# A change to a kernel

A Trainium2 kernel in Tile. Each change is traced through the code before it is run; then its result is given, and at the end why.

## The inputs

From the reference program:

~~~python
kernel_name = 'mk_cond_seq_d2_seqx_r4_11c476'
~~~

The reference program's inputs, by name, type and shape:

~~~text
x: float32 [64, 64, 256]
cond_1024: float32 [64, 256]
mask_BxSxSx11_ik0: int32 [64, 64, 64, 11]
L0_cond_W_self: float32 [256, 512]
L0_cond_b_self: float32 [256]
L0_cond_w_bias: float32 [11]
L0_cond_b_bias: float32 []
L0_cond_Wq: float32 [2, 256, 256]
L0_cond_bq: float32 [2, 256]
L0_cond_Wk: float32 [2, 256, 256]
L0_cond_bk: float32 [2, 256]
L0_cond_Wout: float32 [2, 16, 16, 256]
L0_cond_bout: float32 [2, 256]
L1_cond_Wqkv: float32 [256, 768]
L1_cond_bqkv: float32 [768]
L1_cond_Wproj: float32 [256, 256]
L1_cond_bproj: float32 [256]
L1_cond_W1: float32 [256, 1024]
L1_cond_b1: float32 [1024]
L1_cond_W2: float32 [1024, 256]
L1_cond_b2: float32 [256]
L1_cond_Wt: float32 [256, 1536]
L1_cond_bt: float32 [1536]
L1_cond_g1: float32 [256]
L1_cond_be1: float32 [256]
L1_cond_g2: float32 [256]
L1_cond_be2: float32 [256]
~~~

## The kernel

This version passes the check below.

~~~python
from contextlib import ExitStack
import concourse.bass as bass
import concourse.tile as tile
from concourse import mybir
from concourse.bass import ds, ts
from concourse.masks import make_identity
from concourse._compat import with_exitstack
F32 = mybir.dt.float32
I32 = mybir.dt.int32
AF = mybir.ActivationFunctionType
ALU = mybir.AluOpType
AX = mybir.AxisListType
PSUM = bass.MemoryType.PSUM
DRAM = bass.MemoryType.DRAM
P = 128
B, N, D = 64, 64, 256
H, HD = 16, 16
M = 20
L = 11
MLP = 1024
GB = 8
GT = GB * N
NG = B // GB
NT = GT // P
NEG = -9000000000000000.0
EPS = 1e-5
SCALE = 0.25
_COLS = [
    ("b_self", 2), ("bq0", 2), ("bq1", 2), ("bk0", 2), ("bk1", 2),
    ("bq", 2), ("bk", 2), ("bv", 2), ("bproj", 2), ("b1", 8), ("b2", 2), ("bt", 12),
    ("g1", 2), ("be1", 2), ("g2", 2), ("be2", 2),
]
COL = {}
NCOL = 0
for _n, _c in _COLS:
    COL[_n] = NCOL
    NCOL += _c
@with_exitstack
def graph_attention_then_dit_block(
    ctx: ExitStack,
    tc: tile.TileContext,
    x: bass.AP,
    x_t: bass.AP,
    cond: bass.AP,
    adj: bass.AP,
    adj_t: bass.AP,
    vecs: bass.AP,
    w_self: bass.AP,
    w_bias: bass.AP,
    b_bias: bass.AP,
    wq: bass.AP,
    wk: bass.AP,
    wout: bass.AP,
    bout: bass.AP,
    wqkv: bass.AP,
    wproj: bass.AP,
    w1: bass.AP,
    w2: bass.AP,
    wt: bass.AP,
    out: bass.AP,
):
    nc = tc.nc
    ctx.enter_context(tc.manual_schedule())
    const = ctx.enter_context(tc.tile_pool(name="const", bufs=1))
    wpool = ctx.enter_context(tc.tile_pool(name="weights", bufs=1))
    gp = ctx.enter_context(tc.tile_pool(name="group", bufs=1))
    two = ctx.enter_context(tc.tile_pool(name="two", bufs=2))
    small = ctx.enter_context(tc.tile_pool(name="small", bufs=2))
    dram = ctx.enter_context(tc.tile_pool(name="scratch", bufs=2, space=DRAM))
    ps = ctx.enter_context(tc.tile_pool(name="ps", bufs=1, space=PSUM))
    def unit(name):
        return gp.tile([P, 512], F32, tag="u", name=name, bufs=8)
    turn = [0]
    ring = [4]
    def bank(name):
        turn[0] = (turn[0] + 1) % ring[0]
        return ps.tile([P, 512], F32, tag=f"s{turn[0]}", name=name)
    def pair(which, name):
        return ps.tile([P, 2, 512], F32, tag=which, name=name)
    class Group:
        pass
    groups = [Group() for _ in range(NG)]
    def load_x(g):
        G = groups[g]
        G.x = two.tile([P, NT, D], F32, tag="x_g", name="x_g")
        nc.sync.dma_start(G.x, x[ts(g, GT), :].rearrange("(j p) f -> p j f", p=P))
    def load_xT(g):
        G = groups[g]
        G.xT = gp.tile([P, 2, GT], F32, tag="xT", name="xT")
        nc.sync.dma_start(G.xT, x_t[:, ts(g, GT)].rearrange("(c p) t -> p c t", p=P))
    def load_adj(g):
        G = groups[g]
        G.adj = []
        for src in (adj[ts(g, GT), 0 : M * L], adj_t[ts(g, GT), :]):
            a_d = two.tile([P, NT, M * L], I32, tag="a_d", name="a_d")
            nc.sync.dma_start(a_d, src.rearrange("(j p) c -> p j c", p=P))
            G.adj.append(a_d)
    def load_w(name, src, k, n, eng):
        t = wpool.tile([P, k, n], F32, tag=name, name=name)
        eng.dma_start(t, src.rearrange("(k p) n -> p k n", p=P))
        return t
    load_x(0)
    w_self_sb = load_w("w_self", w_self[0:D], 2, D, nc.scalar)
    vec = const.tile([P, NCOL], F32, name="vec")
    nc.scalar.dma_start(vec, vecs)
    cond_sb = unit("cond_sb")
    nc.sync.dma_start(cond_sb[0:B, 0:D], cond)
    w_self_q = unit("w_self_q").rearrange("p (k n) -> p k n", k=2)
    nc.sync.dma_start(w_self_q, w_self[D : 2 * D].rearrange("(k p) n -> p k n", p=P))
    load_xT(0)
    load_adj(0)
    wb = const.tile([P, L], F32, name="wb")
    nc.gpsimd.dma_start(wb, w_bias.partition_broadcast(P))
    bb = const.tile([P, 1], F32, name="bb")
    nc.gpsimd.dma_start(bb, b_bias.partition_broadcast(P))
    bout_sb = const.tile([4 * M, 2 * D], F32, name="bout_sb")
    nc.gpsimd.dma_start(bout_sb, bout.partition_broadcast(4 * M))
    wk_sb = [load_w(f"wk{d}", wk[d], 2, D, nc.scalar) for d in range(2)]
    wq_sb = [load_w(f"wq{d}", wq[d], 2, D, nc.scalar) for d in range(2)]
    wout_sb = load_w("wout", wout, 2, 2 * D, nc.scalar)
    def col(name, c):
        return vec[:, COL[name] + c : COL[name] + c + 1]
    ident = const.tile([P, P], F32, name="ident")
    make_identity(nc, ident)
    hmask = const.tile([P, 8], F32, name="hmask")
    nc.gpsimd.memset(hmask, SCALE)
    nc.gpsimd.affine_select(
        out=hmask, in_=hmask, pattern=[[-HD, 8]], compare_op=ALU.is_ge, fill=0.0, base=0, channel_multiplier=1
    )
    nc.gpsimd.affine_select(
        out=hmask, in_=hmask, pattern=[[HD, 8]], compare_op=ALU.is_ge, fill=0.0, base=HD - 1, channel_multiplier=-1
    )
    hmask4 = const.tile([P, 4], F32, name="hmask4")
    nc.gpsimd.tensor_tensor(hmask4, hmask[:, 0:4], hmask[:, 4:8], ALU.add)
    mhalf = const.tile([P, 2], F32, name="mhalf")
    nc.gpsimd.memset(mhalf, -0.5)
    vblk = const.tile([6 * M, GB, 3, 6 * HD], F32, name="vblk")
    nc.gpsimd.memset(vblk, 0.0)
    v1 = [const.tile([P, 2, 2, 8, 2, HD], F32, name=f"v1_{i}") for i in range(2)]
    for t in v1:
        nc.gpsimd.memset(t, 0.0)
    siluT = const.tile([P, 2, B], F32, name="siluT")
    qwT = const.tile([P, 2, B], F32, name="qwT")
    gate = const.tile([P, 4, B], F32, name="gate")
    amp1 = const.tile([P, 2, B], F32, name="amp1")
    off1 = const.tile([P, 2, B], F32, name="off1")
    amp2 = const.tile([P, 2, B], F32, name="amp2")
    off2 = const.tile([P, 2, B], F32, name="off2")
    def conditioning_of_self():
        pc = bank("pc")
        for c in range(2):
            nc.tensor.transpose(pc[:, ts(c, B)], cond_sb[0:B, ts(c, P)], ident[0:B, 0:B])
        condT = unit("condT")[:, 0 : 2 * B].rearrange("p (c b) -> p c b", c=2)
        nc.vector.tensor_copy(condT, pc[:, 0 : 2 * B].rearrange("p (c b) -> p c b", c=2))
        nc.scalar.activation(siluT, condT, AF.Silu)
        pq = bank("pqw")
        for c in range(2):
            for k in range(2):
                nc.tensor.matmul(
                    pq[:, ts(c, B)], w_self_q[:, k, ts(c, P)], condT[:, k, :], start=(k == 0), stop=(k == 1)
                )
        nc.vector.tensor_copy(qwT, pq[:, 0 : 2 * B].rearrange("p (c b) -> p c b", c=2))
    tp_of = {}
    def time_projection(t):
        wt_sb = unit("wt_sb").rearrange("p (k n) -> p k n", k=2)
        nc.sync.dma_start(wt_sb, wt[:, ts(t, 2 * P)].rearrange("(k p) n -> p k n", p=P))
        pt = bank("pt")
        for c in range(2):
            for k in range(2):
                nc.tensor.matmul(pt[:, ts(c, B)], wt_sb[:, k, ts(c, P)], siluT[:, k, :], start=(k == 0), stop=(k == 1))
        if t % 3 == 2:
            dst = gate[:, ts(t // 3, 2), :]
        else:
            dst = unit("tp")[:, 0 : 2 * B].rearrange("p (c b) -> p c b", c=2)
        c0 = COL["bt"] + 2 * t
        nc.vector.tensor_tensor(
            dst, pt[:, 0 : 2 * B].rearrange("p (c b) -> p c b", c=2),
            vec[:, c0 : c0 + 2].unsqueeze(2).to_broadcast([P, 2, B]), ALU.add,
        )
        tp_of[t] = dst
        if t % 3 == 1:
            amp, off, g_, be_ = ((amp1, off1, "g1", "be1"), (amp2, off2, "g2", "be2"))[t // 3]
            shift, scale = tp_of[t - 1], tp_of[t]
            for c in range(2):
                nc.vector.tensor_scalar(amp[:, c, :], scale[:, c, :], 1.0, col(g_, c), ALU.add, ALU.mult)
                nc.vector.tensor_scalar(off[:, c, :], scale[:, c, :], 1.0, col(be_, c), ALU.add, ALU.mult)
                nc.vector.tensor_tensor(off[:, c, :], off[:, c, :], shift[:, c, :], ALU.add)
    def nonzero_rows(g):
        G = groups[g]
        rs = small.tile([P, NT], F32, tag="rs", name="rs", bufs=1)
        nc.vector.tensor_reduce(rs, G.x, AX.X, ALU.add)
        nz = small.tile([P, NT], F32, tag="nz", name="nz", bufs=1)
        nc.vector.tensor_scalar(nz, rs, 0.0, None, ALU.not_equal)
        nzd = dram.tile([GT], F32, tag="nzd", name="nzd")
        nc.sync.dma_start(nzd.rearrange("(j p) -> p j", p=P), nz)
        G.nzb = gp.tile([P, GT], F32, tag="nzb", name="nzb")
        nc.sync.dma_start(G.nzb, nzd.partition_broadcast(P))
    def self_features(g, c):
        G = groups[g]
        if c == 0:
            G.sfT = two.tile([P, 2, GT], F32, tag="sfT", name="sfT")
            G.kv = gp.tile([P, 2, GB * M], F32, tag="kv", name="kv")
        tq = gp.tile([P, GT], F32, tag="tq", name="tq")
        nc.gpsimd.tensor_tensor(
            tq.rearrange("p (b n) -> p b n", n=N), G.nzb.rearrange("p (b n) -> p b n", n=N),
            qwT[:, c, ts(g, GB)].unsqueeze(2).to_broadcast([P, GB, N]), ALU.mult,
        )
        pf = bank("pf")
        for k in range(2):
            nc.tensor.matmul(pf, w_self_sb[:, k, ts(c, P)], G.xT[:, k, :], start=(k == 0), stop=(k == 1))
        nc.vector.scalar_tensor_tensor(G.sfT[:, c, :], pf, col("b_self", c), tq, ALU.add, ALU.add)
        nc.gpsimd.tensor_copy(
            G.kv[:, c, :].rearrange("p (b m) -> p b m", m=M),
            G.sfT[:, c, :].rearrange("p (b n) -> p b n", n=N)[:, :, 0:M],
        )
    def mask_step(g, i):
        G = groups[g]
        rows = NT * M
        d, what = divmod(i, 3)
        if i == 0:
            G.cnt = small.tile([P, 2 * rows], F32, tag="cnt", name="cnt", bufs=1)
            G.vb = small.tile([P, 2 * rows], F32, tag="vb", name="vb", bufs=1)
        a3 = G.adj[d].rearrange("p j (m l) -> p (j m) l", l=L) if d < 2 else None
        if d < 2 and what == 0:
            nc.vector.tensor_reduce(G.cnt[:, ts(d, rows)], a3, AX.X, ALU.add)
        elif d < 2 and what == 1:
            nc.vector.tensor_tensor(a3.bitcast(F32), a3, wb.unsqueeze(1).to_broadcast([P, rows, L]), ALU.mult)
        elif d < 2:
            nc.vector.tensor_reduce(G.vb[:, ts(d, rows)], a3.bitcast(F32), AX.X, ALU.add)
        else:
            G.keep = small.tile([P, 2, NT, M], F32, tag="keep", name="keep")
            keep_f = G.keep.rearrange("p d j m -> p (d j m)")
            nc.vector.tensor_scalar(keep_f, G.cnt, 0.0, None, ALU.is_gt)
            G.term = small.tile([P, 2, NT, M], F32, tag="term", name="term")
            term_f = G.term.rearrange("p d j m -> p (d j m)")
            nc.vector.tensor_scalar(term_f, keep_f, -1.0, -NEG, ALU.add, ALU.mult)
            nc.vector.scalar_tensor_tensor(term_f, G.vb, bb, term_f, ALU.add, ALU.add)
    def graph_v(g, h2):
        G = groups[g]
        if h2 == 0:
            G.vd = dram.tile([GB * M, 2 * D], F32, tag="vd", name="vd")
        pv = bank("pv")
        for k in range(2):
            nc.tensor.matmul(
                pv[0 : 4 * M, :], G.kv[:, k, ts(h2, 4 * M)], wout_sb[:, k, :], start=(k == 0), stop=(k == 1)
            )
        v_sb = small.tile([4 * M, 2 * D], F32, tag="v_sb", name="v_sb", bufs=1)
        nc.vector.tensor_tensor(v_sb, pv[0 : 4 * M, :], bout_sb, ALU.add)
        nc.sync.dma_start(G.vd[ts(h2, 4 * M), :], v_sb)
    def graph_v_spread(g):
        src = groups[g].vd.rearrange("(b m) (d f) -> d m b f", m=M, d=2)
        for r in range(3):
            n = (6 if r == 0 else 5) * HD
            first = 0 if r == 0 else (6 + 5 * (r - 1)) * HD
            for d in range(2):
                nc.sync.dma_start(vblk[ds((2 * r + d) * M, M), :, r, 0:n], src[d][:, :, ds(first, n)])
    def graph_k(g, d):
        G = groups[g]
        if d == 0:
            G.kT = gp.tile([P, NT, 2, 2, 2 * M], F32, tag="kT", name="kT")
        pk = bank("pk")
        for c in range(2):
            for k in range(2):
                nc.tensor.matmul(
                    pk[:, ts(c, GB * M)], wk_sb[d][:, k, ts(c, P)], G.kv[:, k, :], start=(k == 0), stop=(k == 1)
                )
        for c in range(2):
            nc.scalar.activation(
                G.kT[:, :, d, c, :], pk[:, ts(c, GB * M)].rearrange("p (j r) -> p j r", j=NT), AF.Identity,
                bias=col(f"bk{d}", c),
            )
    def graph_q(g, d, c):
        G = groups[g]
        if d == 0 and c == 0:
            G.qT = gp.tile([P, 2, 2, GT], F32, tag="qT", name="qT")
        pq = bank("pqT")
        for k in range(2):
            nc.tensor.matmul(pq, wq_sb[d][:, k, ts(c, P)], G.sfT[:, k, :], start=(k == 0), stop=(k == 1))
        nc.scalar.activation(G.qT[:, d, c, :], pq, AF.Identity, bias=col(f"bq{d}", c))
    class Tile:
        pass
    def graph_keys(g, j):
        G = groups[g]
        G.kblk = getattr(G, "kblk", {})
        kblk = G.kblk[j] = two.tile([P, 2, 2, 2, 4 * M], F32, tag="kblk", name="kblk")
        nc.gpsimd.tensor_tensor(
            kblk.rearrange("p d c s (h m) -> p (d c s) h m", h=4),
            G.kT[:, j].rearrange("p d c (s m) -> p (d c s) m", s=2).unsqueeze(2).to_broadcast([P, 8, 4, M]),
            hmask4.unsqueeze(1).unsqueeze(3).to_broadcast([P, 8, 4, M]), ALU.mult,
        )
    def graph_scores(g, j, which):
        G = groups[g]
        t = Tile()
        t.g, t.j = g, j
        t.pa = pair(which, "pa")
        kblk = G.kblk[j]
        for d in range(2):
            for c in range(2):
                for r in range(2):
                    for s in range(2):
                        nc.tensor.matmul(
                            t.pa[ts(s, N), r, ds((2 * d + c) * 4 * M, 4 * M)],
                            G.qT[ts(r, 64), d, c, ds(j * P + s * N, N)],
                            kblk[ts(r, 64), d, c, s, :], start=True, stop=True,
                        )
        return t
    def graph_masked(t):
        G, j = groups[t.g], t.j
        t.w = two.tile([P, H, 2, M], F32, tag="w", name="w")
        for d in range(2):
            nc.vector.tensor_tensor(
                t.w[:, :, d, :].rearrange("p (r h) m -> p r h m", r=2),
                t.pa[:, :, ts(d, 8 * M)].rearrange("p r (h m) -> p r h m", h=8),
                G.keep[:, d, j, :].unsqueeze(1).unsqueeze(1).to_broadcast([P, 2, 8, M]), ALU.mult,
            )
        nc.gpsimd.tensor_tensor(t.w, t.w, G.term[:, :, j, :].unsqueeze(1).to_broadcast([P, H, 2, M]), ALU.add)
    def graph_exp(t):
        wf = t.w.rearrange("p h d m -> p (h d) m")
        mx = small.tile([P, 2 * H], F32, tag="mx", name="mx")
        nc.vector.tensor_reduce(mx, wf, AX.X, ALU.max)
        nc.vector.tensor_tensor(wf, wf, mx.unsqueeze(2).to_broadcast([P, 2 * H, M]), ALU.subtract)
        nc.scalar.activation(wf, wf, AF.Exp)
    def graph_normal(t):
        wf = t.w.rearrange("p h d m -> p (h d) m")
        sm = small.tile([P, 2 * H], F32, tag="sm", name="sm")
        nc.vector.tensor_reduce(sm, wf, AX.X, ALU.add)
        nc.vector.reciprocal(sm, sm)
        nc.gpsimd.tensor_tensor(wf, wf, sm.unsqueeze(2).to_broadcast([P, 2 * H, M]), ALU.mult)
    def graph_turned(t):
        wT = t.wT = gp.tile([6 * M, 6, P], F32, tag="wT", name="wT")
        pa, pb = bank("pwa"), bank("pwb")
        for i in range(6):
            nh = 3 if i < 5 else 1
            nc.tensor.transpose(
                (pa if i < 4 else pb)[0 : 2 * nh * M, ts(i % 4, P)],
                t.w[:, ds(3 * i, nh)].rearrange("p h d m -> p (h d m)"), ident,
            )
        nc.scalar.copy(wT[:, 0:4, :], pa[0 : 6 * M, :].rearrange("p (i t) -> p i t", i=4))
        nc.scalar.copy(wT[:, 4, :], pb[0 : 6 * M, 0:P])
        nc.scalar.copy(wT[0 : 2 * M, 5, :], pb[0 : 2 * M, ts(1, P)])
    def graph_output(t, po):
        G, j, wT = groups[t.g], t.j, t.wT
        for c in range(2):
            nc.tensor.matmul(
                po[:, ts(c, P)], G.sfT[:, c, ts(j, P)], ident, start=(c == 0), stop=False, skip_group_check=True
            )
        for i in range(6):
            nh = 3 if i < 5 else 1
            for s in range(2):
                nc.tensor.matmul(
                    po[ts(s, N), ds(i * 3 * HD, nh * HD)], wT[0 : 2 * nh * M, i, ts(s, N)],
                    vblk[0 : 2 * nh * M, 2 * j + s, 0:nh, ts(i, HD)],
                    start=False, stop=(i == 5), skip_group_check=True,
                )
        if j == 0:
            G.x1 = two.tile([P, NT, D], F32, tag="x1", name="x1")
        nc.vector.scalar_tensor_tensor(G.x1[:, j, :], po[:, 0:D], 0.0, G.x[:, j, :], ALU.max, ALU.add)
    def norm_stats(key, xs, j):
        if j % 2 == 0:
            key.mv = getattr(key, "mv", {})
            key.mv[j // 2] = small.tile([P, 2, 2], F32, tag="mv", name="mv", bufs=3)
        st = small.tile([P, 6], F32, tag="st", name="st")
        nc.vector.bn_stats(st, xs[:, j, :])
        nc.vector.bn_aggr(key.mv[j // 2][:, j % 2, :], st)
    def norm_rstd(key, j2):
        key.rstd = small.tile([P, 2], F32, tag="rstd", name="rstd")
        nc.vector.tensor_scalar(key.rstd, key.mv[j2][:, :, 1], EPS, None, ALU.add)
        nc.gpsimd.tensor_tensor(key.rstd, key.rstd, mhalf, ALU.pow)
    def normed(key, xs, j2):
        key.xn = two.tile([P, 2, D], F32, tag="xn", name="xn")
        for i in range(2):
            nc.vector.tensor_scalar(
                key.xn[:, i, :], xs[:, 2 * j2 + i, :], key.mv[j2][:, i, 0:1], key.rstd[:, i : i + 1],
                ALU.subtract, ALU.mult,
            )
    def modulated(key, hT, j2, amp, off, g):
        pt = bank("phT")
        for c in range(2):
            for i in range(2):
                nc.tensor.transpose(pt[:, ds((2 * c + i) * P, P)], key.xn[:, i, ts(c, P)], ident)
        h4 = hT[:, :, ts(j2, 2 * P)].rearrange("p c (b n) -> p c b n", n=N)
        b4 = ds(g * GB + 4 * j2, 4)
        nc.vector.tensor_tensor(
            h4, pt.rearrange("p (c b n) -> p c b n", c=2, n=N),
            amp[:, :, b4].unsqueeze(3).to_broadcast([P, 2, 4, N]), ALU.mult,
        )
        nc.gpsimd.tensor_tensor(h4, h4, off[:, :, b4].unsqueeze(3).to_broadcast([P, 2, 4, N]), ALU.add)
    def new_hT(name):
        return gp.tile([P, 2, GT], F32, tag=name, name=name)
    def block_qk(g, i, c):
        G = groups[g]
        if i == 1 and c == 0:
            G.qk = gp.tile([P, 2, 2, GT], F32, tag="qk", name="qk")
        pp = bank("pqk")
        for k in range(2):
            nc.tensor.matmul(pp, wqkv_sb[:, k, ds(i * D + c * P, P)], G.hT[:, k, :], start=(k == 0), stop=(k == 1))
        nc.scalar.activation(G.qk[:, i, c, :], pp, AF.Identity, bias=col("bk" if i else "bq", c))
    def block_v(g, j2):
        pv = bank("pv1")
        for t in range(2):
            for k in range(2):
                nc.tensor.matmul(
                    pv[:, ts(t, D)], groups[g].hT[:, k, ts(2 * j2 + t, P)], wqkv_sb[:, k, 2 * D : 3 * D],
                    start=(k == 0), stop=(k == 1),
                )
        pv5 = pv.rearrange("p (t i r e) -> p t i r e", t=2, i=8, r=2)
        for r in range(2):
            nc.scalar.copy(v1[j2][ts(r, N), :, 0, :, r, :], pv5[0:N, :, :, r, :])
            nc.vector.tensor_copy(v1[j2][ts(r, N), :, 1, :, r, :], pv5[N:P, :, :, r, :])
    def block_keys(g, j):
        G = groups[g]
        G.kb = getattr(G, "kb", {})
        kb = G.kb[j] = two.tile([P, 2, 2, 4 * N], F32, tag="kb", name="kb")
        for c in range(2):
            nc.gpsimd.tensor_tensor(
                kb[:, c].rearrange("p s (h m) -> p s h m", h=4),
                G.qk[:, 1, c, ts(j, P)].rearrange("p (s m) -> p s m", s=2).unsqueeze(2).to_broadcast([P, 2, 4, N]),
                hmask4.unsqueeze(1).unsqueeze(3).to_broadcast([P, 2, 4, N]), ALU.mult,
            )
    def block_scores(g, j):
        G = groups[g]
        t = Tile()
        t.g, t.j = g, j
        t.pa = pair("pe", "psc")
        for c in range(2):
            for r in range(2):
                for s in range(2):
                    nc.tensor.matmul(
                        t.pa[ts(s, N), r, ts(c, 4 * N)], G.qk[ts(r, 64), 0, c, ds(j * P + s * N, N)],
                        G.kb[j][ts(r, 64), c, s, :], start=True, stop=True,
                    )
        return t
    def block_exp(t):
        pa3 = t.pa.rearrange("p r (h m) -> p (r h) m", m=N)
        mx = small.tile([P, H], F32, tag="mx1", name="mx1")
        nc.vector.tensor_reduce(mx, pa3, AX.X, ALU.max)
        t.pr = two.tile([P, H, N], F32, tag="pr", name="pr")
        nc.vector.tensor_tensor(t.pr, pa3, mx.unsqueeze(2).to_broadcast([P, H, N]), ALU.subtract)
        nc.scalar.activation(t.pr, t.pr, AF.Exp)
    def block_normal(t):
        sm = small.tile([P, H], F32, tag="sm1", name="sm1")
        nc.vector.tensor_reduce(sm, t.pr, AX.X, ALU.add)
        nc.vector.reciprocal(sm, sm)
        nc.gpsimd.tensor_tensor(t.pr, t.pr, sm.unsqueeze(2).to_broadcast([P, H, N]), ALU.mult)
    def block_turned(t):
        t.pT = gp.tile([P, 8, P], F32, tag="pT", name="pT")
        for q4 in range(2):
            pt = bank("ppT")
            for i in range(4):
                nc.tensor.transpose(
                    pt[:, ts(i, P)], t.pr[:, ts(q4 * 4 + i, 2), :].rearrange("p h m -> p (h m)"), ident
                )
            nc.scalar.copy(t.pT[:, ts(q4, 4), :], pt.rearrange("p (i t) -> p i t", i=4))
    def block_attended(t, pa):
        G, j = groups[t.g], t.j
        for c in range(2):
            for s in range(2):
                for i in range(4):
                    nc.tensor.matmul(
                        pa[ts(i, 32), ds(c * P + s * N, N)],
                        v1[j // 2][:, j % 2, s, 4 * c + i].rearrange("p r e -> p (r e)"),
                        t.pT[:, 4 * c + i, ts(s, N)], start=True, stop=True,
                        tile_position=(0, 32 * i),
                    )
        if j == 0:
            G.aoT = gp.tile([P, 2, GT], F32, tag="aoT", name="aoT")
        nc.vector.tensor_tensor(
            G.aoT[:, :, ts(j, P)], pa[:, 0 : 2 * P].rearrange("p (c t) -> p c t", c=2),
            vec[:, COL["bv"] : COL["bv"] + 2].unsqueeze(2).to_broadcast([P, 2, P]), ALU.add,
        )
    def gated(dst, py, bname, which, g, c):
        nc.vector.scalar_tensor_tensor(
            dst.rearrange("p (b n) -> p b n", n=N), py.rearrange("p (b n) -> p b n", n=N),
            col(bname, c), gate[:, 2 * which + c, ts(g, GB)].unsqueeze(2).to_broadcast([P, GB, N]),
            ALU.add, ALU.mult,
        )
    def block_proj(g, c):
        G = groups[g]
        py = bank("pproj")
        for k in range(2):
            nc.tensor.matmul(py, wproj_sb[:, k, ts(c, P)], G.aoT[:, k, :], start=(k == 0), stop=(k == 1))
        if c == 0:
            G.yT = []
        G.yT.append(unit("yT"))
        gated(G.yT[c], py, "bproj", 0, g, c)
    def residual(yT, dst, res, j2):
        pt = bank("pyT")
        for jj in range(2):
            for c in range(2):
                nc.tensor.transpose(pt[:, ds(jj * D + c * P, P)], yT[c][:, ts(2 * j2 + jj, P)], ident)
        nc.vector.tensor_tensor(
            dst[:, ts(j2, 2), :], pt.rearrange("p (j f) -> p j f", j=2), res[:, ts(j2, 2), :], ALU.add
        )
    def mlp_up(g, m, ps_of):
        G = groups[g]
        if m == 0:
            G.u = []
        pu = ps_of()
        for k in range(2):
            nc.tensor.matmul(pu, w1_sb[:, k, ts(m, P)], G.h2T[:, k, :], start=(k == 0), stop=(k == 1))
        G.u.append(unit("u"))
        nc.scalar.activation(G.u[m], pu, AF.Gelu, bias=col("b1", m))
    def mlp_down(g, c, ms):
        G = groups[g]
        for m in ms:
            if m == 0:
                G.py = ps.tile([P, 512], F32, tag="s3", name="py")
            nc.tensor.matmul(G.py, w2_sb[:, m, ts(c, P)], G.u[m], start=(m == 0), stop=(m == 7))
        if ms[-1] == 7:
            if c == 0:
                y = gp.tile([P, 2, GT], F32, tag="h2T", name="y2T")
                G.y2T = [y[:, i, :] for i in range(2)]
            gated(G.y2T[c], G.py, "b2", 1, g, c)
    def mlp_out(g, j2):
        G = groups[g]
        residual(G.y2T, G.x2, G.x2, j2)
        if j2 == 1:
            nc.sync.dma_start(out[ts(g, GT), :].rearrange("(j p) f -> p j f", p=P), G.x2)
    def none():
        pass
    def slot(g, j, before, fill, beside):
        ring[0] = 3
        turn[0] %= 3
        e_on, c_on = 0 <= g < NG, g + 1 < NG
        E = block_scores(g, j) if e_on else None
        C = graph_scores(g + 1, j, "pc") if c_on else None
        Eb, Cb = before
        fill(0)
        if j + 1 < NT:
            if e_on:
                block_keys(g, j + 1)
            if c_on:
                graph_keys(g + 1, j + 1)
        if E:
            block_exp(E)
        if C:
            graph_masked(C)
        if Eb:
            block_turned(Eb)
        fill(1)
        if Cb:
            graph_turned(Cb)
        if E:
            block_normal(E)
        beside(0)
        fill(2)
        if C:
            graph_exp(C)
        if Eb or Cb:
            pp = pair("pe", "pao")
        if Eb:
            block_attended(Eb, pp[:, 0])
        fill(3)
        if Cb:
            graph_output(Cb, pp[:, 1])
            norm_stats(groups[g + 1], groups[g + 1].x1, j - 1)
        if C:
            graph_normal(C)
        beside(1)
        fill(4)
        return E, C
    def boundary(g, before, first=False):
        Eb, Cb = before
        ring[0] = 4
        e_on, c_on, a_on, m_on = 0 <= g < NG, g + 1 < NG, g + 2 < NG, g - 2 >= 0
        G = groups[g] if e_on else None
        if c_on:
            graph_v(g + 1, 0)
            graph_v(g + 1, 1)
        if m_on:
            mlp_out(g - 2, 0)
            mlp_out(g - 2, 1)
        if c_on:
            graph_k(g + 1, 0)
            graph_k(g + 1, 1)
            graph_keys(g + 1, 0)
        if Eb:
            block_turned(Eb)
        if Cb:
            graph_turned(Cb)
        if c_on:
            graph_q(g + 1, 0, 0)
        if Eb or Cb:
            pp = pair("pe", "pao")
        if Eb:
            block_attended(Eb, pp[:, 0])
        if Cb:
            graph_output(Cb, pp[:, 1])
            norm_stats(G, G.x1, 3)
            norm_rstd(G, 1)
        if c_on:
            graph_v_spread(g + 1)
            graph_q(g + 1, 0, 1)
        if a_on:
            load_x(g + 2)
            load_adj(g + 2)
            load_xT(g + 2)
        if Eb:
            block_proj(g - 1, 0)
        if Cb:
            normed(G, G.x1, 1)
        if Eb:
            block_proj(g - 1, 1)
        if Cb:
            modulated(G, G.hT, 1, amp1, off1, g)
        if c_on:
            graph_q(g + 1, 1, 0)
        K = [Tile(), Tile()]
        if Eb:
            A = groups[g - 1]
            A.x2 = two.tile([P, NT, D], F32, tag="x2", name="x2")
            for j2 in range(2):
                residual(A.yT, A.x2, A.x1, j2)
                for i in range(2):
                    norm_stats(K[j2], A.x2, 2 * j2 + i)
                norm_rstd(K[j2], j2)
        if e_on:
            block_qk(g, 1, 0)
            block_qk(g, 1, 1)
            block_keys(g, 0)
        if Eb:
            for j2 in range(2):
                normed(K[j2], A.x2, j2)
        if e_on:
            block_qk(g, 0, 0)
        if Eb:
            A.h2T = new_hT("h2T")
            modulated(K[0], A.h2T, 0, amp2, off2, g - 1)
        if e_on:
            block_qk(g, 0, 1)
        if Eb:
            modulated(K[1], A.h2T, 1, amp2, off2, g - 1)
        if c_on:
            graph_q(g + 1, 1, 1)
    def period(g):
        m_on, a_on, e_on = g - 1 >= 0, g + 2 < NG, 0 <= g < NG
        banks = {}
        def up(m):
            if m_on:
                mlp_up(g - 1, m, lambda: bank("pu"))
        def up_pair(m, r):
            if m_on:
                if r == 0:
                    banks["p"] = pair("pc", "pu2")
                mlp_up(g - 1, m, lambda: banks["p"][:, r])
        def down(c, *ms):
            if m_on:
                mlp_down(g - 1, c, ms)
        def a_self(c):
            if a_on:
                self_features(g + 2, c)
        def vals(j2):
            if e_on:
                block_v(g, j2)
        def masks(*steps):
            if a_on:
                for i in steps:
                    mask_step(g + 2, i)
        def ln1_half():
            if g + 1 < NG:
                K = groups[g + 1]
                norm_rstd(K, 0)
                normed(K, K.x1, 0)
                K.hT = new_hT("hT")
                modulated(K, K.hT, 0, amp1, off1, g + 1)
        fills = [
            [lambda: up(0), lambda: vals(0), lambda: vals(1), lambda: up_pair(1, 0), lambda: up_pair(2, 1)],
            [lambda: up(3), lambda: down(0, 0, 1), lambda: down(0, 2), lambda: up_pair(4, 0), lambda: up_pair(5, 1)],
            [lambda: up(6), lambda: down(0, 3, 4), lambda: a_self(0), lambda: up_pair(7, 0), lambda: down(0, 5, 6, 7)],
            [lambda: down(1, 0, 1), lambda: down(1, 2, 3), lambda: a_self(1), lambda: down(1, 4, 5), lambda: (ln1_half(), down(1, 6, 7))],
        ]
        besides = [
            [lambda: nonzero_rows(g + 2) if a_on else None, lambda: masks(0)],
            [lambda: masks(1), lambda: masks(2)],
            [lambda: masks(3), lambda: masks(4)],
            [lambda: masks(5, 6), none],
        ]
        before = None, None
        for j in range(NT):
            before = slot(g, j, before, lambda i: fills[j][i](), lambda i: besides[j][i]())
        return before
    conditioning_of_self()
    nonzero_rows(0)
    self_features(0, 0)
    self_features(0, 1)
    wqkv_sb = load_w("wqkv", wqkv, 2, 3 * D, nc.scalar)
    wproj_sb = load_w("wproj", wproj, 2, D, nc.scalar)
    w1_sb = load_w("w1", w1, 2, MLP, nc.scalar)
    w2_sb = load_w("w2", w2, 8, D, nc.scalar)
    for i in range(7):
        mask_step(0, i)
    load_x(1)
    load_adj(1)
    before = None, None
    boundary(-1, before)
    load_xT(1)
    for t in range(6):
        time_projection(t)
    before = period(-1)
    for g in range(NG):
        boundary(g, before)
        before = period(g)
    boundary(NG, before)
    last = NG - 1
    ring[0] = 3
    for m in range(9):
        if m < 8:
            mlp_up(last, m, lambda: bank("pu"))
        if m > 0:
            mlp_down(last, 0, (m - 1,))
    mlp_down(last, 1, tuple(range(8)))
    ring[0] = 4
    mlp_out(last, 0)
    mlp_out(last, 1)
def kernel(**inputs):
    import numpy as np
    import concourse.bacc as bacc
    from concourse.bass_utils import run_bass_kernel_spmd
    a = {k: np.asarray(v) for k, v in inputs.items()}
    l0 = {k[len("L0_cond_"):]: v for k, v in a.items() if k.startswith("L0_cond_")}
    l1 = {k[len("L1_cond_"):]: v for k, v in a.items() if k.startswith("L1_cond_")}
    adj = a["mask_BxSxSx11_ik0"]
    order = np.arange(D).reshape(2, 2, 4, HD).transpose(1, 0, 2, 3).reshape(-1)
    in_order = np.concatenate([order, D + order, 2 * D + np.arange(D)])
    l1["bqkv"], l1["Wqkv"] = l1["bqkv"][in_order], l1["Wqkv"][:, in_order]
    for name in ("Wq", "bq", "Wk", "bk"):
        l0[name] = l0[name][:, order]
    v_order = np.concatenate([np.arange(r, H, 3) for r in range(3)])
    for name in ("Wout", "bout"):
        v = l0[name]
        l0[name] = v.reshape((2, H, HD) + v.shape[3 if name == "Wout" else 2 :])[:, v_order]
    vectors = [
        l0["b_self"], l0["bq"][0], l0["bq"][1], l0["bk"][0], l0["bk"][1],
        l1["bqkv"], l1["bproj"], l1["b1"], l1["b2"], l1["bt"],
        l1["g1"], l1["be1"], l1["g2"], l1["be2"],
    ]
    arrays = {
        "x": a["x"].reshape(B * N, D),
        "x_t": a["x"].reshape(B * N, D).T,
        "cond": a["cond_1024"],
        "adj": adj.reshape(B * N, N * L),
        "adj_t": adj[:, :M].transpose(0, 2, 1, 3).reshape(B * N, M * L),
        "vecs": np.concatenate([v.reshape(-1, P) for v in vectors]).T,
        "w_self": l0["W_self"].T,
        "w_bias": l0["w_bias"],
        "b_bias": l0["b_bias"].reshape(1),
        "wq": l0["Wq"].transpose(0, 2, 1),
        "wk": l0["Wk"].transpose(0, 2, 1),
        "wout": l0["Wout"].transpose(3, 0, 1, 2).reshape(D, 2 * D),
        "bout": l0["bout"].reshape(2 * D),
        "wqkv": l1["Wqkv"],
        "wproj": l1["Wproj"],
        "w1": l1["W1"],
        "w2": l1["W2"],
        "wt": l1["Wt"],
    }
    nc = bacc.Bacc("TRN2", target_bir_lowering=False, num_devices=1)
    sent, args = {}, []
    for name, v in arrays.items():
        v = np.ascontiguousarray(v)
        sent[f"in_{name}"] = v
        args.append(nc.dram_tensor(f"in_{name}", v.shape, mybir.dt.from_np(v.dtype), kind="ExternalInput").ap())
    args.append(nc.dram_tensor("out_0", (B * N, D), F32, kind="ExternalOutput").ap())
    with tile.TileContext(nc) as tc:
        graph_attention_then_dit_block(tc, *args)
    r = run_bass_kernel_spmd(nc, [sent], core_ids=[0])
    return r.results[0]["out_0"].reshape(B, N, D)
~~~

## The check

Each version is built for the chip and then run in the instruction-level simulator with its race detector on. The run must end, and the outputs must be finite and agree with the reference within bounds. A version can fail by a data race, a semaphore race, a deadlock, NaN or inf, wrong values, a read of memory that it has not written, or a refusal by the build. The simulator fills memory that was never written with NaN and refuses most reads of bytes that still belong to an earlier tile. Tile gives a tile its slot at its first write; tiles of one tag take their slots in the order in which the code first writes them, while other ready work may be reordered; a deadlock over slots is found when the kernel is built.

## Change 1, to the kernel above

~~~diff
--- before.py
+++ after.py
@@ -99,15 +99,15 @@
         t = wpool.tile([P, k, n], F32, tag=name, name=name)
         eng.dma_start(t, src.rearrange("(k p) n -> p k n", p=P))
         return t
-    load_x(0)
     w_self_sb = load_w("w_self", w_self[0:D], 2, D, nc.scalar)
+    load_xT(0)
     vec = const.tile([P, NCOL], F32, name="vec")
     nc.scalar.dma_start(vec, vecs)
     cond_sb = unit("cond_sb")
     nc.sync.dma_start(cond_sb[0:B, 0:D], cond)
+    load_x(0)
     w_self_q = unit("w_self_q").rearrange("p (k n) -> p k n", k=2)
-    nc.sync.dma_start(w_self_q, w_self[D : 2 * D].rearrange("(k p) n -> p k n", p=P))
-    load_xT(0)
+    nc.scalar.dma_start(w_self_q, w_self[D : 2 * D].rearrange("(k p) n -> p k n", p=P))
     load_adj(0)
     wb = const.tile([P, L], F32, name="wb")
     nc.gpsimd.dma_start(wb, w_bias.partition_broadcast(P))
@@ -116,8 +116,8 @@
     bout_sb = const.tile([4 * M, 2 * D], F32, name="bout_sb")
     nc.gpsimd.dma_start(bout_sb, bout.partition_broadcast(4 * M))
     wk_sb = [load_w(f"wk{d}", wk[d], 2, D, nc.scalar) for d in range(2)]
+    wout_sb = load_w("wout", wout, 2, 2 * D, nc.scalar)
     wq_sb = [load_w(f"wq{d}", wq[d], 2, D, nc.scalar) for d in range(2)]
-    wout_sb = load_w("wout", wout, 2, 2 * D, nc.scalar)
     def col(name, c):
         return vec[:, COL[name] + c : COL[name] + c + 1]
     ident = const.tile([P, P], F32, name="ident")
@@ -189,11 +189,19 @@
         G = groups[g]
         rs = small.tile([P, NT], F32, tag="rs", name="rs", bufs=1)
         nc.vector.tensor_reduce(rs, G.x, AX.X, ALU.add)
+        G.nzb = gp.tile([P, GT], F32, tag="nzb", name="nzb")
+        if g == 0:
+            nzw = unit("nzw").rearrange("p (j n) -> p j n", j=NT)
+            nc.vector.tensor_scalar(nzw, rs.unsqueeze(2).to_broadcast([P, NT, P]), 0.0, None, ALU.not_equal)
+            pz = bank("pz")
+            for j in range(NT):
+                nc.tensor.matmul(pz[:, ts(j, P)], nzw[:, j, :], ident, start=True, stop=True)
+            nc.scalar.copy(G.nzb, pz)
+            return
         nz = small.tile([P, NT], F32, tag="nz", name="nz", bufs=1)
         nc.vector.tensor_scalar(nz, rs, 0.0, None, ALU.not_equal)
         nzd = dram.tile([GT], F32, tag="nzd", name="nzd")
         nc.sync.dma_start(nzd.rearrange("(j p) -> p j", p=P), nz)
-        G.nzb = gp.tile([P, GT], F32, tag="nzb", name="nzb")
         nc.sync.dma_start(G.nzb, nzd.partition_broadcast(P))
     def self_features(g, c):
         G = groups[g]
@@ -244,7 +252,7 @@
             nc.tensor.matmul(
                 pv[0 : 4 * M, :], G.kv[:, k, ts(h2, 4 * M)], wout_sb[:, k, :], start=(k == 0), stop=(k == 1)
             )
-        v_sb = small.tile([4 * M, 2 * D], F32, tag="v_sb", name="v_sb", bufs=1)
+        v_sb = small.tile([4 * M, 2 * D], F32, tag="v_sb", name="v_sb")
         nc.vector.tensor_tensor(v_sb, pv[0 : 4 * M, :], bout_sb, ALU.add)
         nc.sync.dma_start(G.vd[ts(h2, 4 * M), :], v_sb)
     def graph_v_spread(g):
@@ -405,8 +413,8 @@
                 )
         pv5 = pv.rearrange("p (t i r e) -> p t i r e", t=2, i=8, r=2)
         for r in range(2):
-            nc.scalar.copy(v1[j2][ts(r, N), :, 0, :, r, :], pv5[0:N, :, :, r, :])
-            nc.vector.tensor_copy(v1[j2][ts(r, N), :, 1, :, r, :], pv5[N:P, :, :, r, :])
+            for s in range(2):
+                nc.scalar.copy(v1[j2][ts(r, N), s, :, :, r, :], pv5[ts(s, N), :, :, r, :])
     def block_keys(g, j):
         G = groups[g]
         G.kb = getattr(G, "kb", {})
@@ -458,7 +466,7 @@
                 for i in range(4):
                     nc.tensor.matmul(
                         pa[ts(i, 32), ds(c * P + s * N, N)],
-                        v1[j // 2][:, j % 2, s, 4 * c + i].rearrange("p r e -> p (r e)"),
+                        v1[j // 2][:, s, j % 2, 4 * c + i].rearrange("p r e -> p (r e)"),
                         t.pT[:, 4 * c + i, ts(s, N)], start=True, stop=True,
                         tile_position=(0, 32 * i),
                     )
@@ -491,41 +499,40 @@
         nc.vector.tensor_tensor(
             dst[:, ts(j2, 2), :], pt.rearrange("p (j f) -> p j f", j=2), res[:, ts(j2, 2), :], ALU.add
         )
-    def mlp_up(g, m, ps_of):
+    def mlp_up(g, m):
         G = groups[g]
         if m == 0:
             G.u = []
-        pu = ps_of()
+        pu = bank("pu")
         for k in range(2):
             nc.tensor.matmul(pu, w1_sb[:, k, ts(m, P)], G.h2T[:, k, :], start=(k == 0), stop=(k == 1))
         G.u.append(unit("u"))
         nc.scalar.activation(G.u[m], pu, AF.Gelu, bias=col("b1", m))
-    def mlp_down(g, c, ms):
+    def mlp_down(g, c, *ms):
         G = groups[g]
         for m in ms:
             if m == 0:
                 G.py = ps.tile([P, 512], F32, tag="s3", name="py")
             nc.tensor.matmul(G.py, w2_sb[:, m, ts(c, P)], G.u[m], start=(m == 0), stop=(m == 7))
-        if ms[-1] == 7:
-            if c == 0:
-                y = gp.tile([P, 2, GT], F32, tag="h2T", name="y2T")
-                G.y2T = [y[:, i, :] for i in range(2)]
-            gated(G.y2T[c], G.py, "b2", 1, g, c)
+    def mlp_gated(g, c):
+        G = groups[g]
+        if c == 0:
+            y = gp.tile([P, 2, GT], F32, tag="h2T", name="y2T")
+            G.y2T = [y[:, i, :] for i in range(2)]
+        gated(G.y2T[c], G.py, "b2", 1, g, c)
     def mlp_out(g, j2):
         G = groups[g]
         residual(G.y2T, G.x2, G.x2, j2)
         if j2 == 1:
             nc.sync.dma_start(out[ts(g, GT), :].rearrange("(j p) f -> p j f", p=P), G.x2)
-    def none():
-        pass
-    def slot(g, j, before, fill, beside):
+    def slot(g, j, before, fill):
         ring[0] = 3
         turn[0] %= 3
         e_on, c_on = 0 <= g < NG, g + 1 < NG
+        Eb, Cb = before
         E = block_scores(g, j) if e_on else None
         C = graph_scores(g + 1, j, "pc") if c_on else None
-        Eb, Cb = before
-        fill(0)
+        fill("f0")
         if j + 1 < NT:
             if e_on:
                 block_keys(g, j + 1)
@@ -537,55 +544,52 @@
             graph_masked(C)
         if Eb:
             block_turned(Eb)
-        fill(1)
         if Cb:
             graph_turned(Cb)
+        fill("d0")
         if E:
             block_normal(E)
-        beside(0)
-        fill(2)
+        fill("f1")
         if C:
             graph_exp(C)
-        if Eb or Cb:
-            pp = pair("pe", "pao")
-        if Eb:
-            block_attended(Eb, pp[:, 0])
-        fill(3)
+        if Eb:
+            block_attended(Eb, pair("pe", "pao")[:, 0])
         if Cb:
-            graph_output(Cb, pp[:, 1])
+            graph_output(Cb, pair("pc", "po")[:, 0])
             norm_stats(groups[g + 1], groups[g + 1].x1, j - 1)
+        fill("f2")
         if C:
             graph_normal(C)
-        beside(1)
-        fill(4)
+        fill("d1")
+        fill("f3")
         return E, C
-    def boundary(g, before, first=False):
+    def boundary(g, before):
         Eb, Cb = before
-        ring[0] = 4
+        ring[0] = 4 if g < NG else 3
+        turn[0] %= 3
         e_on, c_on, a_on, m_on = 0 <= g < NG, g + 1 < NG, g + 2 < NG, g - 2 >= 0
         G = groups[g] if e_on else None
         if c_on:
-            graph_v(g + 1, 0)
+            graph_k(g + 1, 0)
+            graph_k(g + 1, 1)
+        if m_on and g < NG:
+            mlp_gated(g - 2, 1)
+        if c_on:
             graph_v(g + 1, 1)
-        if m_on:
+            graph_keys(g + 1, 0)
+        if m_on and g < NG:
             mlp_out(g - 2, 0)
             mlp_out(g - 2, 1)
-        if c_on:
-            graph_k(g + 1, 0)
-            graph_k(g + 1, 1)
-            graph_keys(g + 1, 0)
         if Eb:
             block_turned(Eb)
         if Cb:
             graph_turned(Cb)
         if c_on:
             graph_q(g + 1, 0, 0)
-        if Eb or Cb:
-            pp = pair("pe", "pao")
-        if Eb:
-            block_attended(Eb, pp[:, 0])
+        if Eb:
+            block_attended(Eb, pair("pe", "pao")[:, 0])
         if Cb:
-            graph_output(Cb, pp[:, 1])
+            graph_output(Cb, pair("pc", "po")[:, 0])
             norm_stats(G, G.x1, 3)
             norm_rstd(G, 1)
         if c_on:
@@ -593,8 +597,8 @@
             graph_q(g + 1, 0, 1)
         if a_on:
             load_x(g + 2)
+            load_xT(g + 2)
             load_adj(g + 2)
-            load_xT(g + 2)
         if Eb:
             block_proj(g - 1, 0)
         if Cb:
@@ -614,6 +618,8 @@
                 for i in range(2):
                     norm_stats(K[j2], A.x2, 2 * j2 + i)
                 norm_rstd(K[j2], j2)
+        if g == NG:
+            mlp_down(g - 2, 1, *range(4))
         if e_on:
             block_qk(g, 1, 0)
             block_qk(g, 1, 1)
@@ -624,91 +630,152 @@
         if e_on:
             block_qk(g, 0, 0)
         if Eb:
-            A.h2T = new_hT("h2T")
+            A.h2T = new_hT("h2T") if g < NG else gp.tile([P, 2, GT], F32, tag="hT", name="h2T")
             modulated(K[0], A.h2T, 0, amp2, off2, g - 1)
+        if g == NG:
+            mlp_down(g - 2, 1, *range(4, 8))
         if e_on:
             block_qk(g, 0, 1)
         if Eb:
             modulated(K[1], A.h2T, 1, amp2, off2, g - 1)
         if c_on:
             graph_q(g + 1, 1, 1)
+        if a_on and g >= 0:
+            nonzero_rows(g + 2)
+    def half_normed(g, step):
+        G = groups[g]
+        if step == 0:
+            norm_rstd(G, 0)
+        elif step == 1:
+            normed(G, G.x1, 0)
+        else:
+            G.hT = new_hT("hT")
+            modulated(G, G.hT, 0, amp1, off1, g)
     def period(g):
-        m_on, a_on, e_on = g - 1 >= 0, g + 2 < NG, 0 <= g < NG
-        banks = {}
-        def up(m):
-            if m_on:
-                mlp_up(g - 1, m, lambda: bank("pu"))
-        def up_pair(m, r):
-            if m_on:
-                if r == 0:
-                    banks["p"] = pair("pc", "pu2")
-                mlp_up(g - 1, m, lambda: banks["p"][:, r])
+        m, n, a = g - 1, g + 1, g + 2
+        def up(*ms):
+            return [(mlp_up, m, i) for i in ms] if m >= 0 else []
         def down(c, *ms):
-            if m_on:
-                mlp_down(g - 1, c, ms)
-        def a_self(c):
-            if a_on:
-                self_features(g + 2, c)
-        def vals(j2):
-            if e_on:
-                block_v(g, j2)
+            return [(mlp_down, m, c) + ms] if m >= 0 and (g < NG - 1 or c == 0) else []
         def masks(*steps):
-            if a_on:
-                for i in steps:
-                    mask_step(g + 2, i)
-        def ln1_half():
-            if g + 1 < NG:
-                K = groups[g + 1]
-                norm_rstd(K, 0)
-                normed(K, K.x1, 0)
-                K.hT = new_hT("hT")
-                modulated(K, K.hT, 0, amp1, off1, g + 1)
+            return [(mask_step, a, i) for i in steps] if a < NG else []
+        def ahead(f, *args):
+            return [(f, a) + args] if a < NG else []
+        def next_(f, *args):
+            return [(f, n) + args] if n < NG else []
         fills = [
-            [lambda: up(0), lambda: vals(0), lambda: vals(1), lambda: up_pair(1, 0), lambda: up_pair(2, 1)],
-            [lambda: up(3), lambda: down(0, 0, 1), lambda: down(0, 2), lambda: up_pair(4, 0), lambda: up_pair(5, 1)],
-            [lambda: up(6), lambda: down(0, 3, 4), lambda: a_self(0), lambda: up_pair(7, 0), lambda: down(0, 5, 6, 7)],
-            [lambda: down(1, 0, 1), lambda: down(1, 2, 3), lambda: a_self(1), lambda: down(1, 4, 5), lambda: (ln1_half(), down(1, 6, 7))],
-        ]
-        besides = [
-            [lambda: nonzero_rows(g + 2) if a_on else None, lambda: masks(0)],
-            [lambda: masks(1), lambda: masks(2)],
-            [lambda: masks(3), lambda: masks(4)],
-            [lambda: masks(5, 6), none],
+            {
+                "d0": masks(0),
+                "f1": [(block_v, g, 0)],
+                "f2": [(block_v, g, 1)],
+                "d1": masks(1),
+                "f3": up(0, 1, 2, 3),
+            },
+            {
+                "f0": down(0, 0, 1),
+                "d0": masks(2),
+                "f1": ahead(self_features, 0),
+                "f2": ahead(self_features, 1),
+                "d1": masks(3),
+                "f3": up(4, 5),
+            },
+            {
+                "f0": down(0, 2, 3),
+                "d0": masks(4),
+                "f1": down(0, 4, 5),
+                "f2": ahead(graph_v, 0),
+                "d1": masks(5) + next_(half_normed, 0),
+                "f3": up(6, 7),
+            },
+            {
+                "f0": down(0, 6, 7),
+                "d0": masks(6) + next_(half_normed, 1) + ([(mlp_gated, m, 0)] if m >= 0 else []),
+                "f1": down(1, 0, 1, 2),
+                "f2": next_(half_normed, 2),
+                "f3": down(1, 3, 4, 5, 6, 7),
+            },
         ]
         before = None, None
         for j in range(NT):
-            before = slot(g, j, before, lambda i: fills[j][i](), lambda i: besides[j][i]())
+            def fill(where):
+                for f, *args in fills[j].get(where, []):
+                    f(*args)
+            before = slot(g, j, before, fill)
         return before
+    def first_period():
+        graph_keys(0, 1)
+        c = [graph_scores(0, 0, "pc"), graph_scores(0, 1, "pe")]
+        for i in range(2):
+            graph_masked(c[i])
+        time_projection(0)
+        time_projection(1)
+        graph_keys(0, 2)
+        for i in range(2):
+            graph_exp(c[i])
+        nonzero_rows(1)
+        for i in range(2):
+            graph_normal(c[i])
+        graph_keys(0, 3)
+        time_projection(2)
+        c += [graph_scores(0, 2, "pc"), graph_scores(0, 3, "pe")]
+        for i in range(2):
+            graph_turned(c[i])
+            graph_masked(c[2 + i])
+            if i == 0:
+                self_features(1, 0)
+            graph_output(c[i], bank("po"))
+            norm_stats(groups[0], groups[0].x1, i)
+            graph_exp(c[2 + i])
+            mask_step(1, i)
+        half_normed(0, 0)
+        self_features(1, 1)
+        for i in range(2):
+            graph_normal(c[2 + i])
+            mask_step(1, 2 + i)
+        half_normed(0, 1)
+        graph_v(1, 0)
+        half_normed(0, 2)
+        graph_turned(c[2])
+        time_projection(3)
+        graph_output(c[2], bank("po"))
+        norm_stats(groups[0], groups[0].x1, 2)
+        time_projection(4)
+        time_projection(5)
+        for i in range(4, 7):
+            mask_step(1, i)
+        return None, c[3]
     conditioning_of_self()
     nonzero_rows(0)
     self_features(0, 0)
     self_features(0, 1)
+    for i in range(7):
+        mask_step(0, i)
+    graph_v(0, 0)
+    boundary(-1, (None, None))
     wqkv_sb = load_w("wqkv", wqkv, 2, 3 * D, nc.scalar)
     wproj_sb = load_w("wproj", wproj, 2, D, nc.scalar)
     w1_sb = load_w("w1", w1, 2, MLP, nc.scalar)
     w2_sb = load_w("w2", w2, 8, D, nc.scalar)
-    for i in range(7):
-        mask_step(0, i)
-    load_x(1)
-    load_adj(1)
-    before = None, None
-    boundary(-1, before)
-    load_xT(1)
-    for t in range(6):
-        time_projection(t)
-    before = period(-1)
+    before = first_period()
     for g in range(NG):
         boundary(g, before)
         before = period(g)
     boundary(NG, before)
     last = NG - 1
+    mlp_gated(last - 1, 1)
     ring[0] = 3
-    for m in range(9):
-        if m < 8:
-            mlp_up(last, m, lambda: bank("pu"))
-        if m > 0:
-            mlp_down(last, 0, (m - 1,))
-    mlp_down(last, 1, tuple(range(8)))
+    turn[0] = 0
+    for i in range(9):
+        if i < 8:
+            mlp_up(last, i)
+        if i == 1:
+            mlp_out(last - 1, 0)
+            mlp_out(last - 1, 1)
+        if i > 0:
+            mlp_down(last, 0, i - 1)
+    mlp_gated(last, 0)
+    mlp_down(last, 1, *range(8))
+    mlp_gated(last, 1)
     ring[0] = 4
     mlp_out(last, 0)
     mlp_out(last, 1)
~~~

### Trace

1. Hunks in order.
 - Prologue: `load_xT(0)`, `load_x(0)`, the `w_self_q` queue and the `wout` load are moved.
 - `nonzero_rows`: group 0 goes through `nzw` (tag `u`), a matmul into bank `pz`, and an ACT copy to `nzb`.
 - `v_sb`: default `bufs` (2) instead of 1.
 - `block_v`/`block_attended`: the `t` and `s` axes of `v1` swap, and all copies go to ACT.
 - `mlp_up` takes a bank; `mlp_down` is split from `mlp_gated`.
 - `slot`/`boundary`: outputs go to separate `pe` and `pc` pairs, `graph_k` comes first, the ring is 3 at `g == NG`, and part of group NG-2's second down projection moves into `boundary(NG)`, with `h2T` on tag `hT`.
 - `period` becomes tables, `first_period` is new, and the epilogue is reworked.

2. Prologue. `cond_sb`, `w_self_q`, `condT` and `nzw` take four of the eight `u` slots. All the moved loads still write their tiles before `conditioning_of_self()` and `self_features` read them. It closes.

3. `nonzero_rows(0)`. `nzw[:, j, :]` is [128,128] with nz[p, j] repeated along the free axis. The matmul computes lhsT.T @ ident, so out[m, n] = nz[n, j], the same on every partition. Four 128-column pieces fill 512 fp32, one bank, each with `start=True` on disjoint columns. The Trainium skill, "PSUM — Partial Sum Buffer", says such a start clears bits over the bank but not data; nothing accumulates afterwards. `nz` and `nzd` are written for later groups in the else path. Values hold.

4. `v1`. The write `v1[j2][ts(r, N), s, :, :, r, :]` is [64, 2, 8, 16], from `pv5[ts(s, N), :, :, r, :]`, also [64, 2, 8, 16]. The read `v1[j // 2][:, s, j % 2, 4 * c + i]` uses the same axes, and the zero blocks come from the initial memset. It closes.

5. PSUM: s0 to s3 are four banks, `pc` two, `pe` two: eight. In `slot`, `pair("pc","po")` comes after `graph_masked(C)` has read the scores in `pc`, and the `pe` pair comes after `block_exp(E)`. Both close.

6. Does `py` in s3 collide at the start of `boundary(g)`? Turn count: 6 banks before `boundary(-1)` give 2; 7 more give 1; `first_period` takes 19, giving 0; `boundary(0)` takes 14, giving 2; `period(0)` takes 18 on ring 3, giving 2; `boundary(1)` takes 22, giving 0; `period(1)` takes 26, giving 2. In `boundary(2)`, the first `graph_k` bank is therefore s3, while group 0's `py` is read by `mlp_gated(0, 1)` a few lines later. The PE write waits for that DVE read. The DVE read needs only the already issued down matmuls and `gate`; `graph_k` is evacuated by ACT. The wait runs one way only, so no cycle forms.

7. `first_period`. `kblk` (2 slots): keys 2 come after scores 0, keys 3 after scores 1. `w` (2 slots): `graph_masked(c[2])` follows `graph_turned(c[0])`, and `c[3]` follows `c[1]`. `kv` of group 1 is written after group 0's `graph_k` and `graph_v`. `vblk` is refilled in `boundary(0)` after `graph_output` of tile 3. `x1` and `hT` precede their reads. These close.

8. Steady `u` slots, g < 7: `up` writes u0 to u7 of group g-1, all eight slots. `down(1, 3, 4, 5, 6, 7)` ends slot 3, so every `u` has had its last read issued before `block_proj` in the next boundary asks for two `yT` units. It closes for g = 1 to 6.

9. Last trip, g = 7 (NG = 8). `down` returns a list only if `(g < NG - 1 or c == 0)`; for g = 7, c = 1 it is empty. So after `period(7)`, u0 to u7 of group 6 have been read for c = 0 only, and all eight are still needed. `unit` still has `bufs=8`.

10. `boundary(8)`, in code order: `block_proj(7, 0)` writes `unit("yT")` through a DVE `gated`; `block_proj(7, 1)` writes a second. Which slot can they take? None is free: u0 and u1 must be released first, and their last readers are `mlp_down(6, 1, *range(4))`, m = 0 and 1. That line stands after the block
 `residual(A.yT, A.x2, A.x1, j2)`,
 whose `nc.tensor.transpose(..., yT[c]...)` run on PE.

11. The cycle: PE transposes of `yT` wait for the DVE `gated` write; that write waits for u0's slot; u0's slot waits for the PE matmul of `mlp_down(6, 1, 0)`; that matmul is behind the transposes in PE's written order. The Trainium skill, "TensorE: Matmul & The Clock Gate", states that matmuls stay in program order and only LDWEIGHTS is pulled ahead, so hardware does not break it. Unlike step 6, the closing reader is on the same engine as the blocked instruction.

12. Could reordering at build escape it? The down matmuls themselves need only u0 and `py` in s3, which `mlp_gated(6, 0)` has freed, so hoisting them above the transposes would break the cycle. The kernel enters `tc.manual_schedule()`, which points to the written order per engine; the printed lines do not show its full behaviour.

13. The rest of the tail: `h2T` for group 7 sits on `hT`, whose last reader is `block_v`/`block_qk` of group 7; `y2T` of group 6 keeps `h2T` until `mlp_out(6)`, which precedes `mlp_gated(7, 0)`. Ring 3 keeps s3 for `py`. No fault there.

14. Weighing: values, PSUM and the other tags close. The `u` slots in `boundary(NG)` form a cycle across PE, DVE and the slot release, certain if PE keeps the written order. The forecast is a deadlock over slots, found at the build.

Verdict before the run: it deadlocks (chance of passing: 23 in 100).

### Result

The version deadlocked.

~~~text
DeadlockException: Deadlock detected!
Tile yT_6104 (needed by I-6105, InstTensorScalarPtr from kernel.py::480) is waiting for a slot of tag 'u' of pool 'group' (bufs=8); all of that tag's slots are held by u_5868, u_5873, u_5878, u_5883, u_5944, u_5949, u_6010, u_6015.
If the tiles on a line above must be live at the same time, raise bufs= for their tag or give some of them another tag.
  line 831, in kernel: with tile.TileContext(nc) as tc:
~~~

## Trying a fix

Steps 9 to 11 found this fault. `yT_6104`, refused at `kernel.py::480`, is the `yT` unit that `block_proj(7, 0)` requests in `boundary(8)`; the eight holders, `u_5868` to `u_6015`, are group 6's `u`. Two of them must have their last reads before both projections.

~~~diff
--- before.py
+++ after.py
@@ -600,4 +600,6 @@
             load_xT(g + 2)
             load_adj(g + 2)
+        if g == NG:
+            mlp_down(g - 2, 1, *range(2))
         if Eb:
             block_proj(g - 1, 0)
@@ -620,5 +622,5 @@
                 norm_rstd(K[j2], j2)
         if g == NG:
-            mlp_down(g - 2, 1, *range(4))
+            mlp_down(g - 2, 1, *range(2, 4))
         if e_on:
             block_qk(g, 1, 0)
~~~

The two early down matmuls are the last readers of u0 and u1, so both `yT` units find a slot before any transpose needs them. Six `u` tiles stay live and two `yT` join: eight of eight. `py` in s3 opens earlier, but `mlp_gated(6, 0)` has already read its predecessor and ring 3 keeps other banks off s3. The m order 0 to 7 is unchanged. The residual transposes free both `yT` before the last `mlp_up` calls. A second fault hidden in the epilogue is the remaining risk, and a small one. Chance of passing: 90 in 100.

The patched version passed the check.

The run confirms that eight slots serve this boundary once down terms 0 and 1 come before `block_proj`; the patched version was not run on a chip. The patch removes the cycle and moves only those two matmuls away from their place after `residual`. "before both projections" asks too much: step 11's cycle needs the reads only ahead of the `residual` transposes.

## Why change 1 failed

The rule that decides the case is the check's own: a tile gets its slot at its first write, and a deadlock over slots is found at the build. A slot is freed only after the last accesses of its holder, here reads, so where no other slot of the tag is free and `tc.manual_schedule()` keeps the written order, those reads must not stand behind work that needs the new tile. In the original kernel `period` ran all of `down(1, ...)` before the boundary, which kept `u` free for `yT`.

On a chip. The build stops while the instructions are being ordered, so no program exists and nothing reaches a chip.

The trace in hindsight. The forecast was right, and by the real cause: steps 9 to 11 decided it and hold. Step 12 left open whether the build might hoist the down matmuls, since the behaviour of `tc.manual_schedule()` is not printed; the result settles that it did not. The bank counts of step 6 recount to the same values: 6, 7, 19, 14, 18, 22 and 26. Step 1 says that part of group NG-2's second down projection moves into `boundary(NG)`; all eight of its matmuls do, and only `mlp_gated(last - 1, 1)` stands after that boundary. The trace named no second fault, and the patched version showed none.

To carry over. When a change delays the last readers of a tag's tiles past a phase boundary, count the slots still held at each new tile of that tag on every trip where those reads are delayed. Where none is free and `tc.manual_schedule()` keeps the written order per engine, check that a releasing read is written before any instruction on its engine that waits, directly or through other engines, for the new tile.
